# A change to a kernel

A Trainium2 kernel in raw Bass. Each change is traced through the code before it is run; then its result is given, and at the end why.

## The inputs

From the reference program:

~~~python
kernel_name = 'mk_recurrent_d4_jaxref_r8_c0a422'
~~~

The reference program's inputs, by name, type and shape:

~~~text
L0_attn_hidden_states: float32 [2, 1024, 128]
L0_attn_w_q: float32 [32, 128]
L0_attn_w_k: float32 [32, 128]
L0_attn_w_v: float32 [32, 128]
L0_attn_w_o: float32 [128, 32]
L0_attn_gate: float32 [1]
L0_attn_memory: float32 [32, 32]
L0_attn_memory_norm: float32 [32]
L0_ffn_cond: float32 [4, 512, 64]
L0_ffn_mask: float32 [4, 512]
L0_ffn_W_shared: float32 [128, 128]
L0_ffn_W_expert: float32 [128, 128]
L0_ffn_W_gate: float32 [128, 7]
L0_ffn_bias: float32 [128]
L1_attn_W_in: float32 [128, 512]
L1_attn_b_in: float32 [512]
L1_attn_W_xp: float32 [256, 64]
L1_attn_b_xp: float32 [64]
L1_attn_W_dt: float32 [256, 128]
L1_attn_b_dt: float32 [128]
L1_attn_W_out: float32 [256, 128]
L1_attn_b_out: float32 [128]
L1_attn_A_log: float32 [64]
L1_attn_D: float32 [128]
L1_ffn_norm_weight: float32 [128]
L1_ffn_router_w: float32 [8, 128]
L1_ffn_sw1: float32 [128, 512]
L1_ffn_sb1: float32 [512]
L1_ffn_sw2: float32 [512, 128]
L1_ffn_sb2: float32 [128]
L1_ffn_ew1: float32 [8, 128, 512]
L1_ffn_eb1: float32 [8, 512]
L1_ffn_ew2: float32 [8, 512, 128]
L1_ffn_eb2: float32 [8, 128]
L2_attn_w_G: float32 [8, 4, 128]
L2_attn_b_G: float32 [8, 4]
L2_attn_w_K: float32 [8, 64, 128]
L2_attn_w_V: float32 [8, 64, 128]
L2_attn_w_Q: float32 [8, 64, 128]
L2_attn_w_O: float32 [512, 128]
L2_attn_init_K_rec: float32 [4, 32, 64]
L2_attn_init_V_rec: float32 [4, 32, 64]
L2_ffn_W_r: float32 [128, 128]
L2_ffn_W_k: float32 [128, 128]
L2_ffn_W_v: float32 [128, 128]
L2_ffn_mu_r: float32 [128]
L2_ffn_mu_k: float32 [128]
L3_attn_w_qkv: float32 [192, 128]
L3_attn_w_out: float32 [128, 64]
L3_attn_b_out: float32 [128]
L3_ffn_router_w: float32 [16, 128]
L3_ffn_router_bias: float32 [16]
L3_ffn_up_proj: float32 [16, 128, 64]
L3_ffn_gate_proj: float32 [16, 128, 64]
L3_ffn_down_proj: float32 [16, 64, 128]
L3_ffn_sh_gate: float32 [128, 128]
L3_ffn_sh_up: float32 [128, 128]
L3_ffn_sh_down: float32 [128, 128]
~~~

## The kernel

This version passes the check below. Parts that the changes do not touch are left out, as marked.

~~~python
from contextlib import ExitStack
import numpy as np
import concourse.bass as bass
from concourse import mybir
ALU = mybir.AluOpType
ACT = mybir.ActivationFunctionType
AX = mybir.AxisListType
F32 = mybir.dt.float32
BF16 = mybir.dt.bfloat16
U32 = mybir.dt.uint32
B, T, D = 2, 1024, 128
P = 128
GT = 512
G = T // GT
CT = 128
C = GT // CT
DM = 32
EPS_MEM = 1e-6
EPS = 1e-5
EPS_RMS = 1e-8
NGATE = 7
KVG = 2 * DM + NGATE
ST = 64
E1, H1 = 8, 512
SB = 4
NBLK = 2 * T // P + E1 - 1
NSB = -(-NBLK // SB)
# ... lines 28 to 32 left out
HJ = H1 // P
NH, NE, L, DK = 8, 4, 32, 64
# ... lines 35 to 57 left out
EXP_TANH = "exp_and_others"
# ... lines 59 to 61 left out
PACK0 = [("wqk", 2 * DM), ("wkvg", KVG), ("wsh", D), ("wex", D), ("bias", 1), ("mnorm", DM),
         ("gate", 1)]
SMALL0 = [("mem", DM + 1), ("wo", D)]
PACK1 = [("win", 512), ("wdt", 2 * D), ("wxp", 2 * ST), ("wout", 2 * D), ("rw", E1), ("sw1", H1), ("sw2", HJ * D)]
BIAS1 = [("bin", 4), ("bdt", 1), ("bout", 1), ("dskip", 1), ("wn", 1), ("sb1", HJ), ("sb2", 1), ("eb1", E1 * HJ)]
SMALL1 = [("alog", 1), ("bxp", 1)]
# ... lines 68 to 90 left out
def columns(pack):
    at, out = 0, {}
    for name, n in pack:
        out[name] = (at, at + n)
        at += n
    return out, at
class Steps:
    def __init__(self, sem, batch, reached):
        self.sem, self.batch, self.count, self.reached = sem, batch, 0, reached
    def step(self, *milestone, by=1):
        self.count += by
        if milestone:
            self.reached[(self.batch,) + milestone] = (self.sem.name, self.count)
        return self.sem, by
class Names:
    def __init__(self, table, now):
        self.table, self.now = table, now
# ... lines 108 to 111 left out
def four_layers(nc, known, x_in, cf, cb, p0, s0, p1, b1, s1, eb2, ew1, ew2, p2, bg, p3, wout3, out):
    everything = {}
    with ExitStack() as ctx:
        def sb(name, shape, dt=F32):
            return ctx.enter_context(nc.sbuf_tensor(name, shape, dt))
        sems = {}
        def sem(name):
            sems[name] = ctx.enter_context(nc.semaphore(name))
            return sems[name]
        def at_of(b, *milestone):
            name, value = known[(b,) + milestone] if known else ("stores", 16)
            return sems[name], value
        def packed(tile, pack):
# ... lines 125 to 132 stand in the diff
        w1s = sb("w1s", [P, 2])
        w_ew2 = sb("w_ew2", [P, E1 * H1])
        seeded = w_ew2[:, 0:C * NE * 4 * (L + 1)].rearrange("p (c e b t) -> p c e b t", c=C, e=NE, b=4)
        g2s = sb("g2s", [P, C * 16])
# ... lines 137 to 144 left out
        w2t = sb("w2", [P, columns(PACK2)[1]])
        w_bg = sb("w_bg", [P, 32])
        sum3 = sb("sum3", [P, 3, C * NE], BF16)
        sum_r = sb("sum_r", [P, C * NE])
# ... lines 149 to 156 stand in the diff
        constb = sb("constb", [P, columns(CONSTB)[1]], BF16)
        K, KB = packed(const, CONST), packed(constb, CONSTB)
        ident = K["ident"]
# ... lines 160 to 163 left out
        causal = K["causal"]
# ... lines 165 to 171 left out
        flag = sb("flag", [P, 4])
        half0 = sb("half0", [P, 1])
        half1 = sb("half1", [P, 8])
        neg_a = sb("neg_a", [P, 2])
        xs = sb("x", [P, B, T])
        xn_a = sb("xn_a", [P, T + 1])
        xn_b = sb("xn_b", [P, T])
        xn = [None, xn_b[:, :], xn_a[:, 1:T + 1], xn_b[:, :]]
        xn0 = [xn_a[:, 1:T + 1], xn_b[:, :]]
# ... lines 181 to 183 left out
        tz = sb("tz", [P, GT])
        room = sb("arena", [P, ROOM])
        used, ends = [0], []
        def take(shape, parts=P, dt=F32):
            n = int(np.prod(shape))
            words = n if dt == F32 or dt == U32 else (n + 1) // 2
            v = room[0:parts, used[0]:used[0] + words]
            used[0] += words
            ends.append(used[0])
            if dt != F32:
                v = v.bitcast(dt)
            names = "abcdef"[:len(shape)]
            if len(shape) == 1:
                return v
            return v.rearrange(f"p ({' '.join(names)}) -> p {' '.join(names)}", **dict(zip(names, shape)))
# ... lines 199 to 222 left out
        before = take([E1, 2 * C + 1])
# ... lines 224 to 232 left out
        bias = take([B, NBLK, HJ])
# ... lines 234 to 238 left out
        decay = take([T // 2])
# ... lines 240 to 243 left out
        ssum = take([2, GT])
# ... lines 245 to 272 stand in the diff
        prob = take([3, 4, L * NE])
# ... lines 274 to 324 left out
        banks = ctx.enter_context(nc.psum_tensor("bank", [P, 8, GT], F32))
        bank = [banks[:, i] for i in range(8)]
        ready = {n: sem(f"loaded_{n}") for n in ("norms", "input_0", "input_1", "input_2", "input_3", "first", "one", "experts", "blank", "two", "three")}
# ... lines 328 to 335 left out
        once_v, once_a = Steps(sem("once_vector"), 0, everything), Steps(sem("once_scalar"), 0, everything)
# ... lines 337 to 339 left out
        def gs(g):
            return slice(g * GT, (g + 1) * GT)
        def cs(c):
            return slice(c * CT, (c + 1) * CT)
        def hs(g):
            return slice(g * GT // 2, (g + 1) * GT // 2)
        def half_of(h):
            return slice(h * ST, (h + 1) * ST)
        def streams(makers, now):
            live = {}
            def advance(name):
# ... lines 351 to 354 left out
                next(live[name], None)
                now[:] = kept
            return advance
        with nc.Block() as block:
# ... lines 359 to 378 stand in the diff
                ov = out.rearrange("b p t -> (b p) t")
                for name, pieces in (
                        ("norms", ((const[:, 0:2 * P], cf[:, 0:2 * P]),)),
                        ("input_0", ((xs[:, 0, 0:GT], xv[0:P, 0:GT]),)),
# ... lines 383 to 389 stand in the diff
                    for dst, src in pieces:
                        sp.dma_start(dst, src).then_inc(ready[name], 16)
                sp.wait_ge(*at_of(0, "blank"))
                for n in range(B):
                    sp.dma_start(slots_in[n].rearrange("(b p) d -> p b d", p=P),
                                 work[:, 0:NBLK * P].rearrange("p (b d) -> p b d", d=P)).then_inc(ready["blank"], 16)
# ... lines 396 to 453 left out
            def _(pe):
# ... lines 455 to 457 left out
                def at(*m):
                    return at_of(now[1], *m)
                def step(*m):
                    growing.discard((now[1],) + m)
                    return prog["tensor", now[0], now[1]].step(*m)
                def fresh(ring, *job):
                    while True:
                        i = rings[ring][turn[ring] % 4]
                        turn[ring] += 1
                        if owner.get(i) not in growing:
                            break
                    emptied(i)
                    owner[i] = (now[1],) + job
                    if job[0] in ("ff", "s", "o3", "eo") or job[0:2] == ("xc", 1):
                        growing.add(owner[i])
                    reached[job + ("bank",)] = i
                    return bank[i]
# ... lines 475 to 486 left out
                def mm(o, lhsT, rhs, start=True, stop=True):
                    return nc.tensor.matmul(o, lhsT, rhs, start=start, stop=stop, skip_group_check=True)
# ... lines 489 to 491 left out
                def norm(l, g):
                    if l:
                        pe.wait_ge(*at("x", l, g))
                    mm(fresh("slow", "xc", l, g)[:], center[:], xs[:, now[1], gs(g)]).then_inc(*step("xc", l, g))
                def variance(l, g):
                    pe.wait_ge(*at("sq", l, g))
# ... lines 498 to 559 stand in the diff
                    yield
# ... lines 561 to 564 left out
                    if not now[1]:
                        pe.wait_ge(ready["two"], 32)
# ... lines 567 to 915 left out
                def layer3(g):
# ... lines 917 to 963 left out
                    for i in range(len(units) + 2):
# ... lines 965 to 968 left out
                        if i == 2:
                            ob = fresh("slow", "o3", g)
                            ff = fresh("slow", "ff", 3, g)
# ... lines 972 to 1004 left out
                pe.wait_ge(ready["norms"], 16)
                for n in range(B):
                    now[1] = n
                    for g in range(G):
                        pe.wait_ge(ready[f"input_{n * G + g}"], 16)
                        norm(0, g)
                for n in range(B):
# ... lines 1012 to 1021 stand in the diff
                    advance(name)
# ... lines 1023 to 1036 left out
            def _(act):
                now = [0, 0]
                reached = Names(everything, now)
                def at(*m):
                    return at_of(now[1], *m)
                def held(*job):
                    return known.get((now[1],) + job + ("bank",), 0)
                def psum(*job):
                    return bank[held(*job)]
                def step(*m):
                    return prog["scalar", now[0], now[1]].step(*m)
                def after(*needs):
                    s = s_now()
                    if not s.count and now[0]:
                        s = prog["scalar", now[0] - 1, now[1]]
                    if s.count:
                        act.wait_ge(s.sem, s.count)
                    for m in needs:
                        act.wait_ge(*at(*m))
                def fn(o, i, f, bias=0.0, scale=1.0, **kw):
                    return nc.scalar.activation(o, i, f, bias=bias, scale=scale, **kw)
# ... lines 1058 to 1087 left out
                def norm0():
# ... lines 1089 to 1097 left out
                    def powers0(n, g):
                        now[1] = n
                        act.wait_ge(*at("var", 0, g, "read"))
                        fn(rs0[n][:, g], rs0[n][:, g], ACT.Exp, scale=-0.5).then_inc(*step("rs", 0, g))
# ... lines 1102 to 1105 left out
                    powers0(0, 1)
                    logs0(1, 1)
# ... lines 1108 to 1144 stand in the diff
                    nc.scalar.preload_act_table_set(LN_EXP)
                    yield
                    for g in range(G):
                        act.wait_ge(*at("var", 1, g))
                        fn(sq[:, g], psum("var", 1, g)[:], ACT.Ln, bias=EPS * EPS_RMS, scale=1 + EPS_RMS).then_inc(
# ... lines 1150 to 1162 left out
                    fn(pr[:], psum("rt1")[:, 0:2 * C * E1].rearrange("p (c k) -> p c k", k=E1), ACT.Exp,
                       scale=-1.0).then_inc(*step("rt1", "read"))
# ... lines 1165 to 1366 left out
                    def gated():
                        after(("r2", g))
                        fn(tr[:], psum("r2", g)[:], ACT.Tanh, scale=0.5).then_inc(*step("r2", g, "read"))
                        after(("k2", g))
                        fn(kr[:], psum("k2", g)[:], ACT.Relu).then_inc(*step("k2", g, "read"))
                        after()
                        fn(kr[:], kr[:], ACT.Square).then_inc(*step("kr", g))
# ... lines 1374 to 1455 left out
                def layer3(g):
# ... lines 1457 to 1482 left out
                    for i in range(len(units) + 2):
# ... lines 1484 to 1507 left out
                        if i >= 7 and g == 0:
                            next(ahead, None)
                        if i == len(units):
                            after(("ob3", g))
                            fn(o3[:, g], psum("ob3", g)[0:DK], ACT.Copy).then_inc(*step("o3_s", g))
# ... lines 1513 to 1519 stand in the diff
                now[:] = [4, 0]
# ... lines 1521 to 1533 left out
            def _(dve):
# ... lines 1535 to 1537 left out
                def at(*m):
                    return at_of(now[1], *m)
                def held(*job):
                    return known.get((now[1],) + job + ("bank",), 0)
                def psum(*job):
                    return bank[held(*job)]
                def step(*m):
                    return prog["vector", now[0], now[1]].step(*m)
                def after(*needs):
                    s = prog["vector", now[0], now[1]]
                    if not s.count and now[0]:
                        s = prog["vector", now[0] - 1, now[1]]
                    if s.count:
                        dve.wait_ge(s.sem, s.count)
                    for m in needs:
                        dve.wait_ge(*at(*m))
# ... lines 1554 to 1558 left out
                def add_up(l, g):
                    after()
                    xg = xs[:, now[1], gs(g)]
# ... lines 1562 to 1568 left out
                def merge(l, g, half_s, bias):
                    after(("ff", l, g), ("tz", l, g))
                    v.scalar_tensor_tensor(hz[:], psum("ff", l, g)[:], bias, half_s, ALU.add, ALU.mult).then_inc(
                        *step("ff", l, g, "read"))
                    after()
                    v.scalar_tensor_tensor(hz[:], tz[:], 1.0, hz[:], ALU.add, ALU.mult).then_inc(*step())
# ... lines 1575 to 1582 stand in the diff
                        for g in range(G):
                            dve.wait_ge(*at("rs", 0, g))
                            v.tensor_tensor(xn0[n][:, gs(g)], psum("xc", 0, g)[:], rs0[n][:, g], ALU.mult).then_inc(
                                *step("xn", 0, g))
# ... lines 1587 to 1598 stand in the diff
                    v.tensor_scalar(half1[:, 6:7], W1["bdt"], -1.0, None, ALU.mult).then_inc(*k.step())
                    v.tensor_reduce(flag[:, 2:3], W0["mnorm"], AX.X, ALU.add).then_inc(*k.step())
                    done()
                    v.tensor_scalar(flag[:, 2:3], flag[:, 2:3], EPS_MEM, None, ALU.is_ge).then_inc(*k.step())
                    dve.wait_ge(*at_of(0, "gate exp"))
                    v.tensor_scalar(flag[:, 3:4], flag[:, 3:4], 1.0, None, ALU.add).then_inc(*k.step())
                    done()
# ... lines 1606 to 1699 stand in the diff
                        v.max(tops[:, c], scores[:, c]).then_inc(*step())
# ... lines 1701 to 1704 left out
                    cc = slice(g * C, (g + 1) * C)
                    v.tensor_copy(idf[:, cc], idx[:, cc]).then_inc(*step())
                def combination(g, idf, w1, w2, oh, cm, n, *name):
                    cc = slice(g * C, (g + 1) * C)
# ... lines 1709 to 1818 left out
                    v.tensor_reduce(bias[:, n], bias_f[:], AX.X, ALU.add).then_inc(*step("bias"))
# ... lines 1820 to 2119 left out
                def layer3(g):
# ... lines 2121 to 2165 left out
                    for i in range(len(units) + 2):
# ... lines 2167 to 2180 left out
                        for _ in range(ROUTE3_STEPS[g].get(i, 0)):
                            next(routing[0], None)
                    after(("s", 3, g))
                    v.tensor_scalar(s3h[:], psum("s", 3, g)[:], W3["bout"], 0.5, ALU.add, ALU.mult).then_inc(
# ... lines 2185 to 2191 stand in the diff
                now[:] = [4, 0]
                expert_blocks()
# ... lines 2194 to 2205 left out
            def _(pool):
                now = [1, 0]
                def at(*m):
                    return at_of(now[1], *m)
# ... lines 2210 to 2216 stand in the diff
                    n = now[1]
                    for _ in range(7):
                        yield
                    pool.wait_ge(ready["blank"], 16 * B)
# ... lines 2221 to 2255 left out
                def store_rows(q):
                    n, count = q // NSB, len(blocks_of(q))
# ... lines 2258 to 2335 left out
    def rows(w, p=P):
        return w.reshape(-1, p, w.shape[-1]).transpose(1, 0, 2).reshape(p, -1)
# ... lines 2338 to 2344 left out
    p0 = pack([np.concatenate([a["L0_attn_w_q"], a["L0_attn_w_k"]]).T,
               np.concatenate([a["L0_attn_w_k"], a["L0_attn_w_v"], a["L0_ffn_W_gate"].T]).T,
               a["L0_ffn_W_shared"].T, a["L0_ffn_W_expert"].T, col(a["L0_ffn_bias"]),
               np.repeat(mn[None], P, 0), np.repeat(a["L0_attn_gate"][None], P, 0)], PACK0)
    s0 = pack([np.concatenate([a["L0_attn_memory"], mn[:, None]], 1), a["L0_attn_w_o"].T], SMALL0)
    p1 = pack([a["L1_attn_W_in"], rows(a["L1_attn_W_dt"]), rows(a["L1_attn_W_xp"]), rows(a["L1_attn_W_out"]),
               a["L1_ffn_router_w"].T, a["L1_ffn_sw1"], rows(a["L1_ffn_sw2"])], PACK1)
    b1 = pack([col(a["L1_attn_b_in"]),
               col(a["L1_attn_b_dt"]), col(a["L1_attn_b_out"]), col(a["L1_attn_D"]), col(a["L1_ffn_norm_weight"]),
               col(a["L1_ffn_sb1"]), col(a["L1_ffn_sb2"]), col(a["L1_ffn_eb1"])], BIAS1)
    s1 = pack([col(a["L1_attn_A_log"], ST), col(a["L1_attn_b_xp"], ST)], SMALL1)
# ... lines 2356 to 2373 left out
    cf, cb = constants()
# ... lines 2375 to 2381 left out
    _, known = build({})
# ... lines 2383 to 2385 left out
~~~

## The check

Each version is built for the chip and then run in the instruction-level simulator with its race detector on. The run must end, and the outputs must be finite and agree with the reference within bounds. A version can fail by a data race, a semaphore race, a deadlock, NaN or inf, wrong values, a read of memory that it has not written, or a refusal by the build. The simulator fills memory that was never written with NaN and refuses most reads of bytes that still belong to an earlier tile.

## Change 1, to the kernel above

~~~diff
--- before.py
+++ after.py
@@ -125,8 +125,7 @@
             where, _ = columns(pack)
             return {name: tile[:, a:b] for name, (a, b) in where.items()}
         w0t = sb("w0", [P, columns(PACK0)[1]])
-        w0s_all = sb("w0s", [P, columns(SMALL0)[1]])
-        w0s = w0s_all[0:DM]
+        w0s = sb("w0s", [P, columns(SMALL0)[1]])
         w1t = sb("w1", [P, columns(PACK1)[1]])
         vd = w1t[:, 0:NB * DK].rearrange("p (n d) -> p n d", d=DK)
         w1b = sb("w1b", [P, columns(BIAS1)[1]])
@@ -149,8 +148,7 @@
         sum_t = sb("sum_t", [3 * C * NE, P], BF16)
         w3t = sb("w3", [P, columns(PACK3)[1]])
         w_out3 = sb("w_out3", [DK, D])
-        W0, S0, S1 = packed(w0t, PACK0), packed(w0s, SMALL0), packed(w1s, SMALL1)
-        S0_all = packed(w0s_all, SMALL0)
+        W0, W0S, S1 = packed(w0t, PACK0), packed(w0s, SMALL0), packed(w1s, SMALL1)
         W1 = packed(w1t, PACK1) | packed(w1b, BIAS1)
         W2, W3 = packed(w2t, PACK2), packed(w3t, PACK3)
         const = sb("const", [P, columns(CONST)[1]])
@@ -245,28 +243,24 @@
         hid = take([HJ, GT])
         used[0] = 0
         NG = B * G
-        ek = take([NG, GT], ST)
-        sgq_all = take([NG, GT])
-        sgq = sgq_all[0:DM]
-        sgk_all = take([NG, GT])
-        sgk = sgk_all[0:DM]
+        ek = take([2, GT])
+        sgq = take([GT])
+        sgk = take([GT])
         et = take([NG, C, DM])
         ktok = take([NG, C, DM])
         vtok0 = take([NG, C, 2 * DM])
         logit = take([NG * C, 8])
         att = take([NG, C, P])
-        state_all = take([B, 2 * C + 1, 2, DM + 1])
-        state = state_all[0:DM]
+        state = take([C, 2, DM + 1])
         den = take([NG, C, 2])
         parts = take([NG, C, 2, DM])
         ctok = take([NG, C, DM])
-        comb0_all = take([NG, GT])
-        comb0 = comb0_all[0:DM]
+        comb0 = take([GT])
         tz0 = take([NG, GT])
         gz0 = take([NG, GT])
         top = take([NG * C, 8])
         gw = take([NG * C, 6])
-        ysc = take([NG, C, P])
+        xw = take([NG, GT])
         sq0 = [sq, take([2, GT])]
         rs0 = [rs, take([2, GT])]
         used[0] = KEPT
@@ -359,20 +353,6 @@
             rings = {"quick": [0, 1, 2, 3], "slow": [4, 5, 6, 7]}
             turn = {"quick": 0, "slow": 0}
             owner = {}
-            def staggered(layer, now, together=None):
-                left = [(n, g, layer(g)) for n in range(B) for g in range(G)]
-                while left and together != 0:
-                    for job in list(left):
-                        now[1] = job[0]
-                        if next(job[2], "end") == "end":
-                            left.remove(job)
-                    together = together and together - 1
-                for n in range(B):
-                    now[1] = n
-                    mine = [job[2] for job in left if job[0] == n]
-                    while mine:
-                        mine = [job for job in mine if next(job, "end") != "end"]
-                now[1] = 0
             @block.sync
             def _(sp):
                 xv = x_in.rearrange("b p t -> (b p) t")
@@ -383,7 +363,8 @@
                         ("input_1", ((xs[:, 0, GT:T], xv[0:P, GT:T]),)),
                         ("input_2", ((xs[:, 1, 0:GT], xv[P:2 * P, 0:GT]),)),
                         ("input_3", ((xs[:, 1, GT:T], xv[P:2 * P, GT:T]),)),
-                        ("first", ((const[:, 2 * P:], cf[:, 2 * P:]), (w0t[:], p0), (w0s, s0), (w1b[:], b1), (w1s[half_of(0)], s1), (w1s[half_of(1)], s1),
+                        ("first", ((const[:, 2 * P:], cf[:, 2 * P:]), (w0t[:], p0),
+                                   *((w0s[n * DM:(n + 1) * DM], s0) for n in range(NG)), (w1b[:], b1), (w1s[half_of(0)], s1), (w1s[half_of(1)], s1),
                                    (w_bg[:], bg.rearrange("k a -> a k").to_broadcast([P, 32])))),
                         ("one", ((w1t[:], p1),)),
                         ("experts", ((w_ew2[:].rearrange("p (e j d) -> p e j d", e=E1, j=HJ), ew2),))):
@@ -498,62 +479,98 @@
                     growing.discard((now[1], "xc", l, g))
                     mm(fresh("quick", "var", l, g)[:], mean[:],
                        (sq if l else sq0[now[1]])[:, g]).then_inc(*step("var", l, g))
-                def layer0(g):
-                    n, j = now[1] * G + g, now[1]
-                    xg = xn0[j][:, gs(g)]
-                    pe.wait_ge(*at("xn", 0, g))
-                    o = fresh("quick", "qk0", g)
-                    mm(o[0:2 * DM], W0["wqk"], xg).then_inc(*step("qk0", g))
-                    yield
-                    o = fresh("quick", "kvg0", g)
+                def layer0():
+                    def x0(n):
+                        return xn0[n // G][:, gs(n % G)]
+                    def rows(n):
+                        return slice(n * DM, (n + 1) * DM)
+                    def tokens(n):
+                        pe.wait_ge(*at_of(n // G, "xn", 0, n % G))
+                        o = fresh("quick", "kvg0", n)
+                        for c in range(C):
+                            i = mm(o[:, c * KVG:(c + 1) * KVG], x0(n)[:, cs(c)], W0["wkvg"])
+                        i.then_inc(*step("kvg0", n))
+                    def features(name, columns):
+                        o = fresh("quick", name)
+                        for n in range(NG):
+                            pe.wait_ge(*at_of(n // G, "xn", 0, n % G))
+                            i = mm(o[rows(n)], W0["wqk"][:, columns], x0(n))
+                        i.then_inc(*step(name))
+                    def dense(n):
+                        ff[n] = fresh("slow", "ff", 0, n)
+                        mm(ff[n][:], W0["wsh"], x0(n), stop=False)
+                    ff = [None] * NG
+                    tokens(0)
+                    tokens(1)
+                    features("k0", slice(DM, 2 * DM))
+                    features("q0", slice(0, DM))
+                    tokens(2)
+                    tokens(3)
+                    dense(0)
+                    dense(1)
+                    o = [fresh("quick", "a0", n) for n in range(NG)]
+                    pe.wait_ge(*at("sgk"))
+                    pe.wait_ge(*at("sgq"))
                     for c in range(C):
-                        i = mm(o[:, c * KVG:(c + 1) * KVG], xg[:, cs(c)], W0["wkvg"])
-                    i.then_inc(*step("kvg0", g))
-                    o = fresh("slow", "y0", g)
+                        for n in range(NG):
+                            i = mm(o[n][:, cs(c)], sgk[rows(n), cs(c)], sgq[rows(n), cs(c)])
+                            if c == C - 1:
+                                i.then_inc(*step("a0", n))
+                    dense(2)
+                    dense(3)
+                    o = fresh("quick", "kv0")
+                    for n in range(NG):
+                        pe.wait_ge(*at("vtok0", n))
+                        pe.wait_ge(*at("ktok0", n))
                     for c in range(C):
-                        i = mm(o[:, cs(c)], xg[:, cs(c)], W0["wex"])
-                    i.then_inc(*step("y0", g))
-                    yield
-                    o = fresh("quick", "kv0", g)
-                    pe.wait_ge(*at("vtok0", g))
-                    pe.wait_ge(*at("ktok0", g))
+                        for b in range(B):
+                            first, second = b * G, b * G + 1
+                            mm(o[rows(second), 0:DM + 1], ktok[:, first, c], vtok0[:, first, c, 0:DM + 1], start=c == 0, stop=False)
+                            if c < C - 1:
+                                local = slice((c + 1) * 64, (c + 1) * 64 + DM + 1)
+                                mm(o[rows(first), local], ktok[:, first, c], vtok0[:, first, c, 0:DM + 1], start=c == 0, stop=False)
+                    for c in range(C - 1):
+                        local = slice((c + 1) * 64, (c + 1) * 64 + DM + 1)
+                        for b in range(B):
+                            second = b * G + 1
+                            i = mm(o[rows(second), local], ktok[:, second, c], vtok0[:, second, c, 0:DM + 1], start=False)
+                    i.then_inc(*step("kv0"))
+                    pe.wait_ge(*at("gates0"))
+                    for n in range(NG):
+                        o = fresh("quick", "w0", n)
+                        for c in range(C):
+                            i = nc.tensor.transpose(o[:, cs(c)], gw[:, n * C + c, 5:6].to_broadcast([P, P]), ident[:])
+                        i.then_inc(*step("w0", n))
+                    for n in range(NG):
+                        pe.wait_ge(*at("xw", n))
+                        mm(ff[n][:], W0["wex"], xw[:, n], start=False).then_inc(*step("ff", 0, n))
+                    o = [fresh("quick", "num0", n) for n in range(NG)]
+                    pe.wait_ge(*at("state"))
                     for c in range(C):
-                        i = mm(o[0:DM, c * 64:c * 64 + 64], ktok[:, n, c], vtok0[:, n, c])
-                    i.then_inc(*step("kv0", g))
-                    yield
-                    o = fresh("quick", "a0", g)
-                    pe.wait_ge(*at("sgk", g))
-                    for c in range(C):
-                        i = mm(o[:, cs(c)], sgk_all[:, n, cs(c)], sgq_all[:, n, cs(c)])
-                    i.then_inc(*step("a0", g))
-                    yield
-                    pe.wait_ge(*at("ysc", g))
-                    ff = fresh("slow", "ff", 0, g)
-                    mm(ff[:], W0["wsh"], xg, stop=False)
-                    for c in range(C):
-                        i = mm(ff[:, cs(c)], ysc[:, n, c], ident[:], start=False, stop=c == C - 1)
-                    i.then_inc(*step("ff", 0, g))
-                    o = fresh("quick", "num0", g)
-                    pe.wait_ge(*at("att0", g))
-                    pe.wait_ge(*at("state", g))
-                    for c in range(C):
-                        local = 2 * c * (DM + 1)
-                        mm(o[:, local:local + 2 * (DM + 1)], sgq_all[:, n, cs(c)],
-                           state_all[:, j, g * C + c].rearrange("p k d -> p (k d)"), start=c == 0, stop=False)
-                    for c in range(C):
-                        local = 2 * c * (DM + 1)
-                        i = mm(o[:, local:local + DM + 1], att[:, n, c], vtok0[:, n, c, 0:DM + 1], start=False)
-                    i.then_inc(*step("num0", g))
-                    yield
-                    o = fresh("quick", "ct0", g)
-                    pe.wait_ge(*at("ctok", g))
-                    for c in range(C):
-                        i = nc.tensor.transpose(o[0:DM, cs(c)], ctok[:, n, c], ident[:])
-                    i.then_inc(*step("ct0", g))
-                    yield
-                    o = fresh("slow", "s", 0, g)
-                    pe.wait_ge(*at("comb0", g))
-                    mm(o[:], S0_all["wo"], comb0_all[:, n]).then_inc(*step("s", 0, g))
+                        local = slice(2 * c * (DM + 1), 2 * (c + 1) * (DM + 1))
+                        for n in range(NG):
+                            mm(o[n][:, local], sgq[rows(n), cs(c)], state[rows(n), c].rearrange("p k d -> p (k d)"),
+                               start=c == 0, stop=False)
+                    for n in range(NG):
+                        pe.wait_ge(*at("att0", n))
+                        for c in range(C):
+                            local = 2 * c * (DM + 1)
+                            i = mm(o[n][:, local:local + DM + 1], att[:, n, c], vtok0[:, n, c, 0:DM + 1], start=False)
+                        i.then_inc(*step("num0", n))
+                    for b in range(B):
+                        o = fresh("quick", "ct0", b)
+                        for n in (b * G, b * G + 1):
+                            pe.wait_ge(*at("ctok", n))
+                        for c in range(C):
+                            for n in (b * G, b * G + 1):
+                                i = mm(o[rows(n), cs(c)], ctok[:, n, c], ident[:])
+                        i.then_inc(*step("ct0", b))
+                    for b in range(B):
+                        o = [fresh("slow", "s", 0, b * G + g) for g in range(G)]
+                        pe.wait_ge(*at("comb0", b))
+                        for g in range(G):
+                            n = b * G + g
+                            mm(o[g][:], W0S["wo"][rows(n)], comb0[rows(n)]).then_inc(*step("s", 0, n))
                 def front():
                     for g in range(G):
                         norm(1, g)
@@ -1012,10 +1029,10 @@
                     now[1] = n
                     for g in range(G):
                         variance(0, g)
-                pe.wait_ge(ready["first"], 16 * 7)
+                pe.wait_ge(ready["first"], 16 * 10)
                 now[1] = 0
                 mm(fresh("quick", "mb")[:, 0:2], mean[:], w1b[:, 4:6]).then_inc(*step("mb"))
-                staggered(layer0, now)
+                layer0()
                 pe.wait_ge(ready["one"], 16)
                 now[:] = [1, 0]
                 for name in FIRST:
@@ -1108,37 +1125,42 @@
                     powers0(1, 0)
                     powers0(1, 1)
                     now[1] = 0
-                    act.wait_ge(ready["first"], 16 * 7)
+                    act.wait_ge(ready["first"], 16 * 10)
                     fn(flag[:, 3:4], W0["gate"], ACT.Exp, scale=-1.0).then_inc(*once_a.step("gate exp"))
                     fn(neg_a[:, 0:1], S1["alog"], ACT.Exp).then_inc(*once_a.step("a exp"))
-                def layer0(g):
-                    n = now[1] * G + g
-                    after(("qk0", g))
-                    qk = psum("qk0", g)[0:2 * DM]
-                    fn(ek[:, n], qk, ACT.Relu, scale=-1.0).then_inc(*step())
-                    after()
-                    fn(ek[:, n], ek[:, n], ACT.Exp, scale=-1.0).then_inc(*step("ek", g))
-                    yield
-                    act.wait_ge(*at_of(0, "consts"))
-                    after(("kvg0", g))
-                    kv = psum("kvg0", g)[:, 0:C * KVG].rearrange("p (c k) -> p c k", k=KVG)
-                    fn(vtok0[:, n, :, 0:DM], kv[:, :, DM:2 * DM], ACT.Copy).then_inc(*step("vtok0", g))
-                    fn(et[:, n], kv[:, :, 0:DM], ACT.Relu, scale=-1.0).then_inc(*step())
-                    after()
-                    fn(et[:, n], et[:, n], ACT.Exp, scale=-1.0).then_inc(*step("et", g))
-                    yield
-                    after(("gdiff", g))
-                    fn(gw[:, n * C:(n + 1) * C, 1], gw[:, n * C:(n + 1) * C, 0], ACT.Exp).then_inc(
-                        *step("gexp", g))
-                    yield
-                    after(("ff", 0, g))
-                    fn(tz0[:, n], psum("ff", 0, g)[:], ACT.Tanh, scale=0.5, bias=half0[:]).then_inc(*step("tz", 0, g))
-                    fn(gz0[:, n], psum("ff", 0, g)[:], ACT.Identity, scale=0.5, bias=half0[:]).then_inc(
-                        *step("ff", 0, g, "read"))
-                    yield
-                    after(("ct0", g))
-                    fn(comb0[:, n], psum("ct0", g)[0:DM], ACT.Copy).then_inc(*step("comb0", g))
-                    reached[("ct0", g, "read")] = reached[("comb0", g)]
+                def layer0():
+                    def tokens(n):
+                        act.wait_ge(*at("kvg0", n))
+                        kv = psum("kvg0", n)[:, 0:C * KVG].rearrange("p (c k) -> p c k", k=KVG)
+                        fn(vtok0[:, n, :, 0:DM], kv[:, :, DM:2 * DM], ACT.Copy).then_inc(*step("vtok0", n))
+                        fn(et[:, n], kv[:, :, 0:DM], ACT.Relu, scale=-1.0).then_inc(*step())
+                        after()
+                        fn(et[:, n], et[:, n], ACT.Exp, scale=-1.0).then_inc(*step("et", n))
+                    def features(name, k):
+                        act.wait_ge(*at(name))
+                        fn(ek[:, k], psum(name)[:], ACT.Relu, scale=-1.0).then_inc(*step())
+                        after()
+                        fn(ek[:, k], ek[:, k], ACT.Exp, scale=-1.0).then_inc(*step("e" + name))
+                    tokens(0)
+                    tokens(1)
+                    features("k0", 0)
+                    features("q0", 1)
+                    tokens(2)
+                    tokens(3)
+                    act.wait_ge(*at("gdiff"))
+                    fn(gw[:, :, 1], gw[:, :, 0], ACT.Exp).then_inc(*step("gexp"))
+                    nc.scalar.preload_act_table_set(EXP_TANH)
+                    act.wait_ge(*at("consts"))
+                    for n in range(NG):
+                        act.wait_ge(*at("ff", 0, n))
+                        fn(tz0[:, n], psum("ff", 0, n)[:], ACT.Tanh, scale=0.5, bias=half0[:]).then_inc(*step("tz", 0, n))
+                        fn(gz0[:, n], psum("ff", 0, n)[:], ACT.Identity, scale=0.5, bias=half0[:]).then_inc(
+                            *step("ff", 0, n, "read"))
+                    for b in range(B):
+                        half = slice(b * G * DM, (b + 1) * G * DM)
+                        act.wait_ge(*at("ct0", b))
+                        fn(comb0[half], psum("ct0", b)[half], ACT.Copy).then_inc(*step("comb0", b))
+                        reached[("ct0", b, "read")] = reached[("comb0", b)]
                 def front():
                     for g in range(G):
                         square(1, g)
@@ -1513,7 +1535,7 @@
                             reached[("ob3", g, "read")] = reached[("o3_s", g)]
                     gate(3, g, psum("ff", 3, g)[:], 0.0, ("ff", 3, g))
                 norm0()
-                staggered(layer0, now)
+                layer0()
                 now[:] = [1, 0]
                 for name in FIRST:
                     advance(name)
@@ -1575,8 +1597,6 @@
                     add_up(l, g)
                 def norm0():
                     v.memset(tz[:, 0:GT // 2], 0.0).then_inc(*once_v.step("zeros"))
-                    for unused in (w0s_all[DM:2 * DM], w0s_all[2 * DM:P], sgq_all[:], sgk_all[:], comb0_all[:]):
-                        v.memset(unused, 0.0).then_inc(*once_v.step("padded"))
                     dve.wait_ge(*at_of(0, "memsets"))
                     for n in range(B):
                         now[1] = n
@@ -1587,12 +1607,20 @@
                             reached[("xc", 0, g, "read")] = reached[("xn", 0, g)]
                     now[1] = 0
                     k = once_v
-                    dve.wait_ge(ready["first"], 16 * 7)
+                    dve.wait_ge(ready["first"], 16 * 10)
+                    dve.wait_ge(*at_of(0, "a exp"))
+                    v.tensor_scalar(neg_a[:, 0:1], neg_a[:, 0:1], -1.0, None, ALU.mult).then_inc(*k.step())
+                    dve.wait_ge(k.sem, k.count)
+                    dve.wait_ge(*at_of(0, "mb"))
+                    v.tensor_tensor(neg_a[:, 1:2], neg_a[:, 0:1], bank[known.get((0, "mb", "bank"), 0)][:, 0:1],
+                                    ALU.mult).then_inc(*k.step("decay scale"))
+                    everything[(0, "mb", "read")] = everything[(0, "decay scale")]
+                def constants0():
+                    k = once_v
                     def done():
                         dve.wait_ge(k.sem, k.count)
-                    for n in range(B):
-                        v.tensor_copy(state[:, n, :, 1], S0["mem"].rearrange("p (a d) -> p a d", a=1).to_broadcast(
-                            [DM, 2 * C + 1, DM + 1])).then_inc(*k.step())
+                    v.tensor_copy(state[:, :, 1], W0S["mem"].rearrange("p (a d) -> p a d", a=1).to_broadcast(
+                        [P, C, DM + 1])).then_inc(*k.step())
                     v.tensor_scalar(half0[:], W0["bias"], 0.5, None, ALU.mult).then_inc(*k.step())
                     v.tensor_scalar(half1[:, 0:4], W1["bin"], 0.5, None, ALU.mult).then_inc(*k.step())
                     v.tensor_scalar(half1[:, 4:6], w1b[:, 5:7], 0.5, None, ALU.mult).then_inc(*k.step())
@@ -1606,94 +1634,98 @@
                     v.reciprocal(flag[:, 3:4], flag[:, 3:4]).then_inc(*k.step())
                     done()
                     v.tensor_tensor(flag[:, 1:2], flag[:, 3:4], flag[:, 2:3], ALU.mult).then_inc(*k.step())
-                    v.tensor_scalar(flag[:, 0:1], flag[:, 3:4], -1.0, 1.0, ALU.mult, ALU.add).then_inc(*k.step())
-                    dve.wait_ge(*at_of(0, "a exp"))
-                    v.tensor_scalar(neg_a[:, 0:1], neg_a[:, 0:1], -1.0, None, ALU.mult).then_inc(*k.step())
-                    done()
-                    dve.wait_ge(*at_of(0, "mb"))
-                    v.tensor_tensor(neg_a[:, 1:2], neg_a[:, 0:1], bank[known.get((0, "mb", "bank"), 0)][:, 0:1],
-                                    ALU.mult).then_inc(*k.step("consts"))
-                    everything[(0, "mb", "read")] = everything[(0, "consts")]
+                    v.tensor_scalar(flag[:, 0:1], flag[:, 3:4], -1.0, 1.0, ALU.mult, ALU.add).then_inc(*k.step("consts"))
                     done()
                 def gate_weights():
+                    dve.wait_ge(*at("gexp"))
+                    v.tensor_scalar(gw[:, :, 2], gw[:, :, 1], 1.0, None, ALU.add).then_inc(*step())
+                    after()
+                    v.reciprocal(gw[:, :, 3], gw[:, :, 2]).then_inc(*step())
+                    after()
+                    v.tensor_tensor(gw[:, :, 4], gw[:, :, 1], gw[:, :, 3], ALU.mult).then_inc(*step())
+                    after()
+                    v.tensor_tensor(gw[:, :, 5], gw[:, :, 4], gw[:, :, 3], ALU.add).then_inc(*step("gates0"))
+                def layer0():
+                    def tokens(n):
+                        cc = slice(n * C, (n + 1) * C)
+                        kv = psum("kvg0", n)[:, 0:C * KVG].rearrange("p (c k) -> p c k", k=KVG)
+                        dve.wait_ge(*at("kvg0", n))
+                        v.tensor_copy(logit[:, cc, 0:NGATE], kv[:, :, 2 * DM:KVG]).then_inc(*step())
+                        after(("et", n))
+                        v.scalar_tensor_tensor(ktok[:, n], kv[:, :, 0:DM], 0.0, et[:, n], ALU.max,
+                                               ALU.add).then_inc(*step("ktok0", n))
+                        reached[("kvg0", n, "read")] = reached[("ktok0", n)]
+                        for c in range(n * C, (n + 1) * C):
+                            v.max(top[:, c], logit[:, c]).then_inc(*step())
+                    def features(name, out, k):
+                        dve.wait_ge(*at("e" + name))
+                        v.scalar_tensor_tensor(out[:], psum(name)[:], 0.0, ek[:, k], ALU.max, ALU.add).then_inc(
+                            *step("sg" + name[0]))
+                        reached[(name, "read")] = reached[("sg" + name[0],)]
+                    def combined(n):
+                        dve.wait_ge(*at("num0", n))
+                        r = psum("num0", n)[:, 0:2 * C * (DM + 1)].rearrange("p (c k d) -> p c k d", c=C, k=2)
+                        v.tensor_scalar(den[:, n], r[:, :, :, DM], EPS_MEM, None, ALU.max).then_inc(*step())
+                        after()
+                        v.reciprocal(den[:, n], den[:, n]).then_inc(*step())
+                        after()
+                        v.tensor_tensor(den[:, n], den[:, n], flag[:, 0:2].rearrange(
+                            "p (a k) -> p a k", a=1).to_broadcast([P, C, 2]), ALU.mult).then_inc(*step())
+                        after()
+                        v.tensor_tensor(parts[:, n], r[:, :, :, 0:DM], den[:, n].rearrange(
+                            "p c (k a) -> p c k a", a=1).to_broadcast([P, C, 2, DM]), ALU.mult).then_inc(
+                            *step("num0", n, "read"))
+                        after()
+                        v.tensor_tensor(ctok[:, n], parts[:, n, :, 0], parts[:, n, :, 1], ALU.add).then_inc(
+                            *step("ctok", n))
+                    def gated(n):
+                        dve.wait_ge(*at("ff", 0, n, "read"))
+                        v.scalar_tensor_tensor(gz0[:, n], tz0[:, n], 1.0, gz0[:, n], ALU.add, ALU.mult).then_inc(
+                            *step("gz0", n))
+                    tokens(0)
+                    tokens(1)
+                    features("k0", sgk, 0)
+                    features("q0", sgq, 1)
+                    tokens(2)
+                    tokens(3)
+                    after()
+                    v.tensor_tensor(gw[:, :, 0], top[:, :, 1], top[:, :, 0], ALU.subtract).then_inc(*step("gdiff"))
+                    constants0()
+                    gate_weights()
+                    for n in range(NG):
+                        dve.wait_ge(*at("a0", n))
+                        v.tensor_tensor(att[:, n], psum("a0", n)[:].rearrange("p (c k) -> p c k", k=P),
+                                        causal[:].rearrange("p (a k) -> p a k", a=1).to_broadcast([P, C, P]),
+                                        ALU.mult).then_inc(*step("att0", n))
+                        reached[("a0", n, "read")] = reached[("att0", n)]
+                    dve.wait_ge(*at("kv0"))
+                    for b in range(B):
+                        second = slice((b * G + 1) * DM, (b * G + 2) * DM)
+                        v.tensor_copy(state[second, 0, 0], psum("kv0")[second, 0:DM + 1]).then_inc(*step())
+                    for c in range(1, C):
+                        after()
+                        v.tensor_tensor(state[:, c, 0], state[:, c - 1, 0], psum("kv0")[:, c * 64:c * 64 + DM + 1],
+                                        ALU.add).then_inc(*step("state"))
+                    reached[("kv0", "read")] = reached[("state",)]
+                    for n in range(NG):
+                        dve.wait_ge(*at("w0", n))
+                        v.tensor_tensor(xw[:, n], xn0[n // G][:, gs(n % G)], psum("w0", n)[:], ALU.mult).then_inc(*step("xw", n))
+                        reached[("w0", n, "read")] = reached[("xw", n)]
+                    for b in range(B):
+                        for n in (b * G, b * G + 1):
+                            gated(n)
+                        for n in (b * G, b * G + 1):
+                            combined(n)
                     for b in range(B):
                         for g in range(G):
-                            dve.wait_ge(*at_of(b, "gexp", g))
-                    v.tensor_scalar(gw[:, :, 2], gw[:, :, 1], 1.0, None, ALU.add).then_inc(*step())
-                    after()
-                    v.reciprocal(gw[:, :, 3], gw[:, :, 2]).then_inc(*step())
-                    after()
-                    v.tensor_tensor(gw[:, :, 4], gw[:, :, 1], gw[:, :, 3], ALU.mult).then_inc(*step())
-                    after()
-                    v.tensor_tensor(gw[:, :, 5], gw[:, :, 4], gw[:, :, 3], ALU.add).then_inc(*step("gates0"))
-                def layer0(g):
-                    n, j = now[1] * G + g, now[1]
-                    cc = slice(n * C, (n + 1) * C)
-                    qk = psum("qk0", g)
-                    kv = psum("kvg0", g)[:, 0:C * KVG].rearrange("p (c k) -> p c k", k=KVG)
-                    after(("ek", g))
-                    v.scalar_tensor_tensor(sgq[:, n], qk[0:DM], 0.0, ek[0:DM, n], ALU.max,
-                                           ALU.add).then_inc(*step())
-                    v.scalar_tensor_tensor(sgk[:, n], qk[DM:2 * DM], 0.0, ek[DM:2 * DM, n], ALU.max,
-                                           ALU.add).then_inc(*step("sgk", g))
-                    reached[("qk0", g, "read")] = reached[("sgk", g)]
-                    yield
-                    after(("kvg0", g), ("et", g))
-                    v.tensor_copy(logit[:, cc, 0:NGATE], kv[:, :, 2 * DM:KVG]).then_inc(*step())
-                    v.scalar_tensor_tensor(ktok[:, n], kv[:, :, 0:DM], 0.0, et[:, n], ALU.max,
-                                           ALU.add).then_inc(*step("ktok0", g))
-                    reached[("kvg0", g, "read")] = reached[("ktok0", g)]
-                    after()
-                    for c in range(n * C, (n + 1) * C):
-                        v.max(top[:, c], logit[:, c]).then_inc(*step())
-                    after()
-                    v.tensor_tensor(gw[:, cc, 0], top[:, cc, 1], top[:, cc, 0], ALU.subtract).then_inc(
-                        *step("gdiff", g))
-                    yield
-                    for c in range(C):
-                        k = g * C + c
-                        after(("kv0", g), *([("state", g - 1)] if g and not c else []))
-                        v.tensor_tensor(state[:, j, k + 1, 0], state[:, j, k, 0],
-                                        psum("kv0", g)[0:DM, c * 64:c * 64 + DM + 1], ALU.add).then_inc(*step("state", g))
-                    reached[("kv0", g, "read")] = reached[("state", g)]
-                    yield
-                    if not n:
-                        gate_weights()
-                    dve.wait_ge(*at_of(0, "gates0"))
-                    after(("y0", g))
-                    v.tensor_tensor(ysc[:, n], psum("y0", g)[:].rearrange("p (c k) -> p c k", k=P),
-                                    gw[:, cc, 5:6].to_broadcast([P, C, P]), ALU.mult).then_inc(*step("ysc", g))
-                    reached[("y0", g, "read")] = reached[("ysc", g)]
-                    after(("a0", g))
-                    v.tensor_tensor(att[:, n], psum("a0", g)[:].rearrange("p (c k) -> p c k", k=P),
-                                    causal[:].rearrange("p (a k) -> p a k", a=1).to_broadcast([P, C, P]),
-                                    ALU.mult).then_inc(*step("att0", g))
-                    reached[("a0", g, "read")] = reached[("att0", g)]
-                    yield
-                    after(("num0", g))
-                    r = psum("num0", g)[:, 0:2 * C * (DM + 1)].rearrange("p (c k d) -> p c k d", c=C, k=2)
-                    v.tensor_scalar(den[:, n], r[:, :, :, DM], EPS_MEM, None, ALU.max).then_inc(*step())
-                    after()
-                    v.reciprocal(den[:, n], den[:, n]).then_inc(*step())
-                    after()
-                    v.tensor_tensor(den[:, n], den[:, n], flag[:, 0:2].rearrange(
-                        "p (a k) -> p a k", a=1).to_broadcast([P, C, 2]), ALU.mult).then_inc(*step())
-                    after()
-                    v.tensor_tensor(parts[:, n], r[:, :, :, 0:DM], den[:, n].rearrange(
-                        "p c (k a) -> p c k a", a=1).to_broadcast([P, C, 2, DM]), ALU.mult).then_inc(
-                        *step("num0", g, "read"))
-                    after()
-                    v.tensor_tensor(ctok[:, n], parts[:, n, :, 0], parts[:, n, :, 1], ALU.add).then_inc(
-                        *step("ctok", g))
-                    yield
-                    after(("ff", 0, g, "read"))
-                    v.scalar_tensor_tensor(gz0[:, n], tz0[:, n], 1.0, gz0[:, n], ALU.add, ALU.mult).then_inc(
-                        *step())
-                    yield
-                    after(("s", 0, g))
-                    v.tensor_tensor(gz0[:, n], psum("s", 0, g)[:], gz0[:, n], ALU.mult).then_inc(*step("s", 0, g, "read"))
-                    after()
-                    v.tensor_tensor(xs[:, j, gs(g)], xs[:, j, gs(g)], gz0[:, n], ALU.add).then_inc(*step("x", 1, g))
+                            n = b * G + g
+                            now[1] = 0
+                            after(("s", 0, n))
+                            v.tensor_tensor(gz0[:, n], psum("s", 0, n)[:], gz0[:, n], ALU.mult).then_inc(*step("s", 0, n, "read"))
+                            after()
+                            now[1] = b
+                            v.tensor_tensor(xs[:, b, gs(g)], xs[:, b, gs(g)], gz0[:, n], ALU.add).then_inc(*step("x", 1, g))
+                    now[1] = 0
                 def top2(g, scores, tops, idx, idf, n):
                     after()
                     for c in range(g * C, (g + 1) * C):
@@ -2185,7 +2217,7 @@
                         *step("s", 3, g, "read"))
                     merge(3, g, s3h[:], 0.0)
                 norm0()
-                staggered(layer0, now, 5)
+                layer0()
                 now[:] = [1, 0]
                 for name in FIRST:
                     advance(name)
@@ -2210,7 +2242,7 @@
                 def step(*m):
                     return prog["gpsimd", now[0], now[1]].step(*m)
                 for tile, value, name in ((xn_a[:, 0:1], 0.0, "edge"), (vtok0[:], 1.0, "ones"),
-                                          (logit[:], -3e38, "logits"), (state_all[:], 0.0, "memsets"),
+                                          (logit[:], -3e38, "logits"), (state[:], 0.0, "memsets"),
                                           (work[:, 0:NBLK * P], 0.0, "blank")):
                     nc.gpsimd.memset(tile, value).then_inc(*once.step(name))
                 def front():
~~~

### Trace

1. The diff, in order.
- `w0s` becomes [128, 161]; `S0_all` goes, `W0S` comes.
- Arena: `ek` [2,512], `sgq`/`sgk`/`comb0` [512], `state` [4,2,33], all on 128 partitions with group n on rows 32n..32n+31; `ysc` is replaced by `xw` [4,512].
- `staggered` is removed.
- `ready["first"]` gets four copies of `s0`.
- PE `layer0()` is rewritten for n = 0..3: banks `kvg0`, `k0`, `q0`, `ff`, `a0`, `kv0`, `w0`, `num0`, `ct0`, `s`.
- The waits on `first` go from 16*7 to 16*10 on PE, ACT and DVE.
- ACT `layer0()` is rewritten; the `consts` wait moves behind `gexp`.
- DVE: the `padded` memsets are removed, `constants0` is split off, `layer0()` is rewritten.
- Pool memset: `state[:]`.

2. Count on `first`: const, w0t, four `w0s` slices, w1b, two `w1s` halves, w_bg = 10 DMAs, 160. The three waits in the diff use `16 * 10`, the full count. The four slices cover rows 0..127 of `w0s`, so its padding memsets are not needed. `sgq`, `sgk` are written whole by `features`, and `comb0` by two halves of 64 rows.

3. Quick ring, banks 0..3. Before `layer0`: four `var` (turns 0-3), `mb` bank 0. Then kvg0 0→1, kvg0 1→2, k0→3, q0→0, kvg0 2→1, kvg0 3→2, a0 0..3→3,0,1,2, kv0→3, w0 0..3→0,1,2,3, num0→0,1,2,3, ct0 0→0, ct0 1→1. `emptied` is left out; by name it waits for the owner's "read" milestone. Does each one come without a cycle?
- q0 needs `("mb","read")` = `decay scale`, now in DVE `norm0`, ahead of `layer0`.
- a0 0..3 need k0, q0, kvg0 2, kvg0 3 read: DVE `features` and `tokens`, which depend on earlier PE work and on ACT's `features` and `tokens`, themselves released by that PE work.
- kv0 needs `att0 0`: DVE reaches it after `gdiff`, `constants0`, `gate_weights`; ACT's `gexp` waits on `gdiff` only, and `consts` is waited after it.
- w0 3 needs `("kv0","read")` = last `state`; DVE does state before the `xw` loop.
- ct0 0 needs `num0 0 read` in `combined(0)`, behind `gated(0)`, `gated(1)`, which need `ff` stepped earlier on PE.
No cycle appears. Slow ring: ff 0..3 take 4..7 and are `growing` until `step("ff",0,n)`; s 0,1 take 4,5 after `ff read`; s 2 is then `growing`-free bank 6, s 3 bank 7.

4. Row tiles. `a0`, `num0` first pass and `s` use K=32 operands at partitions 32n, each into its own bank `o[n]`, so different row tiles never share a bank at once. In `num0`, the full-array `att` matmul follows the row-tile matmul in the same bank; it is a different tiling mode, and matmuls complete in program order per the Trainium skill, "TensorE: Matmul & The Clock Gate". Start partitions 0/32/64/96 match between `sgk[rows(n)]` and `sgq[rows(n)]`. Whether the builder takes 96 cannot be seen in the printed lines.

5. Accumulation in `kv0`, bank 3. Quadrant 1 (second, b=0): c=0 `start` clears bits, writes columns 0:33; c=1..3 accumulate, giving the sum of group 0's four chunks. Quadrant 0: c=0 `start` writes 64:97, c=1 writes 128:161, c=2 192:225 with bits clear, so they overwrite. The later loop writes quadrant 1 at 64:97, 128:161, 192:225 with `start=False`, bits clear since the one start there. The Trainium skill, "PSUM — Partial Sum Buffer", states that zero regions are per bank and quadrant, so the start in quadrant 0 leaves quadrant 1's sum alone. DVE: `state[second,0,0]` gets the total; `state[:,c,0] = state[:,c-1,0] + kv0[:, c*64:c*64+33]` for c=1..3 reads columns written on all four quadrants. `state[first,0,0]` stays at the Pool zero. The values match the old recurrence. `num0`: one start per bank at c=0 over all 128 partitions, disjoint 66-column pieces, then accumulation; 264 columns fit.

6. `xw`: the transpose of `gw[:, n*C+c, 5:6].to_broadcast([P,P])` puts token weights along columns; `xw = xn0 * w`, and `W0["wex"].T @ xw` adds onto the `wsh` product. This equals the old `ysc` path. The step-0 transposed operand is new; the Trainium skill does not say it is refused, and this stays a build risk.

7. The `ones` and `logits` memsets against ACT `tokens`. The old ACT code had `act.wait_ge(*at_of(0, "consts"))` before writing `vtok0`; the new one writes after `at("kvg0", n)` only. Chain: Pool steps edge, ones, logits, memsets on `once`; DVE `dve.wait_ge(*at_of(0, "memsets"))` precedes `xn`; PE waits `xn` before `kvg0`; ACT waits `kvg0`. That chain orders them, and also the DVE writes of `logit` and `state`.

8. PSUM sharing of `kvg0`. DVE `tokens(n)`: `dve.wait_ge(*at("kvg0", n))` then `v.tensor_copy(logit[:, cc, 0:NGATE], kv[:, :, 2 * DM:KVG])`. ACT `tokens(n)`: `act.wait_ge(*at("kvg0", n))` then the Copy from `kv[:, :, DM:2 * DM]` and the Relu from `kv[:, :, 0:DM]`. For n=0 both engines are released by the same PE increment and read bank 1, all 128 partitions. The old DVE line was `after(("kvg0", g), ("et", g))` ahead of the `logit` copy; `et` steps after ACT's `after()` on both PSUM reads. In the new code `after(("et", n))` stands after the `logit` copy. ACT waits on nothing from DVE between `kvg0` and its reads, and `consts` now comes later. The PSUM page warns that two engines on one bank and quadrant collide, read against read included, even on disjoint columns. Nothing orders these two reads, for n=0 and equally for n=1 (bank 2), n=2 (bank 1) and n=3 (bank 2). Whether the detector counts a read-read pair on disjoint columns is not printed; the hardware rule makes it a conflict.

9. Other cross-engine PSUM reads. `k0`/`q0`: DVE waits `"e" + name`, stepped after ACT's Relu finished. `ff`: ACT only. `a0`, `kv0`, `w0`, `num0`, `s`: DVE only. `ct0 b`: ACT only, its half. These hold.

10. Same-engine DVE order. `v.max(top[:, c], logit[:, c])` follows the `logit` copy with `after(("et", n))` between, which waits on the DVE count. `gate_weights` reads `gw[:,:,1]` after `gexp`; `gexp` follows `gdiff`. In the state section, `after()` precedes each add. `combined` reads `flag[:, 0:2]` after `done()` in `constants0`. PE's read of `state[:, :, 1]` follows `state`, later than that `done()`. In the tail, `after(("s",0,n))` with `now[1]=0` covers `gz0`; the next `after()` covers the multiply before the add, which steps batch b's semaphore. PE reads `vtok0`, `ktok` after explicit waits.

11. Arena: `ek` shrinks 2048→1024 words, `sgq`, `sgk`, `comb0` 2048→512 each, `state` 1188→264, `xw` equals `ysc` at 2048. Space shrinks. The shifted offsets alias later-layer tiles whose layout is left out; no verdict rests on them.

12. Weighing. No deadlock, count error or value error was found. The one unordered pair is the DVE `logit` copy against ACT's `vtok0`/`et` reads of the same `kvg0` bank, present on every schedule and met early in layer 0. A build refusal over partition 96 or the broadcast transpose would come earlier but has no printed support. The forecast is a PSUM bank conflict, with a pass as the alternative if the detector ignores read-read pairs.

Verdict before the run: it fails with a data race (chance of passing: 36 in 100).

### Result

The version failed with a data race.

~~~text
PsumBankConflict: PSUM bank conflict (core 0): DVE READ(bank) and the earlier Activation READ(bank) both use PSUM bank 1, partitions 0-31, and nothing orders them: the earlier instruction is Activation instruction #16 and engine DVE is only synchronized with Activation instructions through #14.
Prior Instruction I-6526 : ACT Activation out=[dt.float32@arena_set+2048:[[25952, 128], [1, 128]]] in=[dt.float32@bank_set+512:[[4096, 128], [71, 4], [1, 32]], 0, -1, 0] func=ActivationFunctionType.Relu  update:S[l0_b0_scalar]++1
Current Instruction I-8224 : DVE TensorCopy wait:S[l0_b0_tensor]>=6 out=[dt.float32@arena_set+4096:[[25952, 128], [8, 4], [1, 7]]] in=[dt.float32@bank_set+576:[[4096, 128], [71, 4], [1, 7]]]  update:S[l0_b0_vector]++1
~~~

## Trying a fix

Step 8 found it: DVE I-8224, the `logit` copy released by `l0_b0_tensor` >= 6, reads bank 1 beside Activation I-6526 (#16), the `et` Relu; DVE knows Activation only through #14. The same line serves all four groups, and step 9's other pairs hold.

~~~diff
--- before.py
+++ after.py
@@ -1650,10 +1650,10 @@
                         cc = slice(n * C, (n + 1) * C)
                         kv = psum("kvg0", n)[:, 0:C * KVG].rearrange("p (c k) -> p c k", k=KVG)
-                        dve.wait_ge(*at("kvg0", n))
+                        after(("kvg0", n), ("et", n))
                         v.tensor_copy(logit[:, cc, 0:NGATE], kv[:, :, 2 * DM:KVG]).then_inc(*step())
-                        after(("et", n))
                         v.scalar_tensor_tensor(ktok[:, n], kv[:, :, 0:DM], 0.0, et[:, n], ALU.max,
                                                ALU.add).then_inc(*step("ktok0", n))
                         reached[("kvg0", n, "read")] = reached[("ktok0", n)]
+                        after()
                         for c in range(n * C, (n + 1) * C):
                             v.max(top[:, c], logit[:, c]).then_inc(*step())
~~~

`et` follows both ACT reads of the bank, so every DVE read of `kvg0` now comes after them. The added `after()` keeps `v.max` behind the `logit` copy, which the moved wait no longer does. ACT needs nothing from DVE before `et`, so no cycle arises, and no semaphore count changes. The remaining risk is a fault hidden further on: arena aliasing, row tiles at partition 96, or the broadcast transpose. A pass is somewhat more likely. Chance of passing: 66 in 100.

The patched version passed the check.

The pass confirms that no DVE read of `kvg0` now races ACT's, and that the banks, partition 96 and the transpose hold in the check; nothing was run on a chip. It cures the fault. It gives up the overlap of these reads, and the `logit` copy now also waits for ACT's `Exp`, which reads no PSUM; the leading DVE self-wait and the `kvg0` wait, which `et` implies, are spare. "ACT needs nothing from DVE before `et`" holds only directly: `kvg0` needs DVE's earlier `xn`.

## Why change 1 failed

The Trainium skill, "PSUM — Partial Sum Buffer", states the rule: two engines may not use one bank and quadrant at once, reads against reads and disjoint columns included. On a chip this raises `PSUM_COLLISION` and can corrupt the values read.

Before the change, `after(("kvg0", g), ("et", g))` stood ahead of the `logit` copy. The change left only `dve.wait_ge(*at("kvg0", n))` there, and that one PE increment releases ACT's reads of the same bank too.

The trace in hindsight. Step 8 decided it and holds, with the right engines, bank and moved `et` wait; the message settles its doubt about read-read pairs. The patched version's pass shows that the build accepts partition 96 and the broadcast transpose (steps 4 and 6), and that the new arena offsets (step 11) bring no fault in this check. Step 3 rested on the left-out `emptied`.

To carry over. When a rewrite moves a wait on another engine's milestone past a PSUM access, list every engine that reads or writes the same quadrant of that bank after the PE increment and find an ordering by semaphores between each two of them. Reads of disjoint columns of one bank and quadrant by two engines still collide when nothing orders them.
